# A change to a kernel

A Trainium2 kernel in Tile for eight cores. Each change is traced through the code before it is run; then its result is given, and at the end why.

## The inputs

From the reference program:

~~~python
kernel_name = 'mk_xattn_ffn_d1_seqx_r8_dc7007'
~~~

The reference program's inputs, by name, type and shape, before any split over the cores:

~~~text
x: bfloat16 [32, 64, 256]
ctx_2048: bfloat16 [32, 64, 256]
L0_xattn_Wq: bfloat16 [64, 64]
L0_xattn_bq: bfloat16 [64]
L0_xattn_Wk: bfloat16 [64, 64]
L0_xattn_bk: bfloat16 [64]
L0_xattn_Wv: bfloat16 [64, 64]
L0_xattn_bv: bfloat16 [64]
L0_xattn_Wo: bfloat16 [64, 64]
L0_xattn_bo: bfloat16 [64]
L0_ffn_w1: bfloat16 [704, 256]
L0_ffn_w2: bfloat16 [256, 704]
L0_ffn_w3: bfloat16 [704, 256]
~~~

## The kernel

This version passes the check below.

~~~python
import math
import ml_dtypes
import numpy as np
import concourse.bass as bass
import concourse.tile as tile
from concourse import mybir
F32 = mybir.dt.float32
BF16 = mybir.dt.bfloat16
F16 = mybir.dt.float16
ALU = mybir.AluOpType
ACTF = mybir.ActivationFunctionType
AX = mybir.AxisListType
NH, KC, T, C = 8, 8, 256, 64
HID = 704
HS = HID // 8
EPS = 1e-5
def input_shard_spec():
    ax = ("core_a", "core_b", "hbm")
    return {
        "x": (ax, None, None),
        "ctx_2048": (ax, None, None),
        "L0_ffn_w1": (ax, None),
        "L0_ffn_w3": (ax, None),
        "L0_ffn_w2": (None, ax),
    }
def _consts():
    inv = 1.0 / (10000.0 ** (np.arange(0, KC, 2, dtype=np.float32) / KC))
    ang = np.arange(T, dtype=np.float32)[None, :] * inv[:, None]
    cos, sin = np.cos(ang), np.sin(ang)
    r = np.arange(128) % 32
    f = r % 4
    qt = np.where((r < 16)[:, None], cos[f], sin[f])
    kt = np.where(((r // 8) % 2 == 0)[:, None], cos[f], sin[f])
    tabs = np.concatenate([qt, kt], axis=1).astype(np.float16)
    sel = np.zeros((2, 64, 256), np.float32)
    for h in range(NH):
        for rr in range(32):
            col = h * 32 + rr
            j = rr % 8
            for which in range(2):
                plain = (rr < 16) if which == 0 else ((rr // 8) % 2 == 0)
                if plain:
                    sel[which, h * 8 + j, col] = 1.0
                elif j < 4:
                    sel[which, h * 8 + j + 4, col] = -1.0
                else:
                    sel[which, h * 8 + j - 4, col] = 1.0
    pack = np.zeros((128, 1024), np.uint16)
    pack[0:64, 0:256] = sel[0].astype(ml_dtypes.bfloat16).view(np.uint16)
    pack[64:128, 0:256] = sel[1].astype(ml_dtypes.bfloat16).view(np.uint16)
    pack[:, 256:768] = tabs.view(np.uint16)
    pack[:, 768:896] = np.eye(128, dtype=np.float32).astype(ml_dtypes.bfloat16).view(np.uint16)
    pack[:, 896:1024] = np.eye(128, dtype=np.float16).view(np.uint16)
    return pack.view(ml_dtypes.bfloat16)
def kernel(tc, ins, outs):
    nc = tc.nc
    out = outs[0]
    pack_d = nc.inline_tensor(_consts(), "const_pack")
    ET = mybir.EngineType
    with (
        tc.sbuf_pool(name="cst", bufs=1) as cst,
        tc.sbuf_pool(name="wk", bufs=2) as wk,
        tc.sbuf_pool(name="pp", bufs=6) as ppool,
        tc.psum_pool(name="ps", bufs=1) as ps,
        tc.psum_pool(name="pj", bufs=2) as pjp,
        tc.psum_pool(name="pso", bufs=1) as pso,
        tc.psum_pool(name="pss", bufs=2) as pss,
    ):
        xs = cst.tile([128, 2, T], BF16, name="xs")
        cs = cst.tile([128, 2, T], BF16, name="cs")
        pack = cst.tile([128, 1024], BF16, name="pack")
        wqk = cst.tile([128, 64], BF16, name="wqk")
        wvo = cst.tile([64, 2, 64], BF16, name="wvo")
        bqk = cst.tile([128, 1], BF16, name="bqk")
        bvo = cst.tile([128, 2], BF16, name="bvo")
        w13 = cst.tile([HS, 2, 256], BF16, name="w13")
        w2s = cst.tile([128, 2, HS], BF16, name="w2s")
        wmine = cst.tile([128, 608], BF16, name="wmine")
        wall = cst.tile([128, 8, 608], BF16, name="wall")
        wsum = cst.tile([128, 4], F32, name="wsum")
        wsums = cst.tile([128, 8, 4], F32, name="wsums")
        every = [cst.tile([128, 8, T], BF16, name=f"every{p}") for p in range(2)]
        mine = [cst.tile([128, T], BF16, name=f"mine{p}") for p in range(2)]
        cc_ctx = tc.collective(
            replica_groups=[list(range(8))],
            shared_outs=[wsums[:], wall[:], every[0][:], every[1][:]],
            sems=4,
        )
        def col(n):
            return ins[f"L0_xattn_{n}"][:].rearrange("(a b) -> a b", b=1)
        sel = pack[:, 0:256]
        tabs = pack[:, 256:768].bitcast(F16).rearrange("q (a t) -> q a t", a=2)
        idb = pack[:, 768:896]
        idh = pack[:, 896:1024].bitcast(F16)
        mhalf = cst.tile([128, 1], F32, name="mhalf")
        phalf = cst.tile([128, 1], F32, name="phalf")
        ones = cst.tile([128, 128], F32, name="ones")
        scr = cst.tile([128, 1], F32, name="scr")
        wrm = cst.tile([128, 512], BF16, name="wrm")
        v9 = [cst.tile([128, 2, NH, 9], BF16, name=f"v9_{b}") for b in range(4)]
        woT = cst.tile([128, 128], F16, name="woT")
        poall = pso.tile([128, 2, 2, NH, 9], F32, name="poall")
        wqs = cst.tile([128, 256], F16, name="wqs")
        wks = cst.tile([128, 256], BF16, name="wks")
        wvT = cst.tile([128, 64], BF16, name="wvT")
        bias = cst.tile([128, 4], F32, name="bias")
        bo2 = cst.tile([128, 1], F32, name="bo2")
        wm = cst.tile([128, 3], F32, name="wm")
        wsc = cst.tile([128, 3], F32, name="wsc")
        xn = [cst.tile([128, T], F16, name=f"xn{p}") for p in range(2)]
        on = [cst.tile([128, 2, 128], F16, name=f"on{p}") for p in range(2)]
        S2 = (EPS / 127.0) ** 2
        def loads():
            nc.sync.dma_start(out=xs[:], in_=ins["x"].rearrange("(p a) c t -> (a c) p t", a=2))
            nc.scalar.dma_start(out=pack[:, 0:768], in_=pack_d[:, 0:768])
            nc.sync.dma_start(out=wqk[0:64, :], in_=ins["L0_xattn_Wq"][:, :])
            nc.sync.dma_start(out=cs[:], in_=ins["ctx_2048"].rearrange("(p a) c t -> (a c) p t", a=2))
            nc.sync.dma_start(out=bqk[0:64, :], in_=col("bq"))
            nc.sync.dma_start(out=w13[:, 0, :], in_=ins["L0_ffn_w1"][:, :])
            nc.sync.dma_start(out=w13[:, 1, :], in_=ins["L0_ffn_w3"][:, :])
            nc.sync.dma_start(out=w2s[:], in_=ins["L0_ffn_w2"].rearrange("(k q) h -> q k h", q=128))
            nc.sync.dma_start(out=pack[:, 768:1024], in_=pack_d[:, 768:1024])
            nc.sync.dma_start(out=wvo[:, 0, :], in_=ins["L0_xattn_Wv"][:, :])
            nc.sync.dma_start(out=wvo[:, 1, :], in_=ins["L0_xattn_Wo"][:, :])
            nc.gpsimd.dma_start(out=wqk[64:128, :], in_=ins["L0_xattn_Wk"][:, :])
            nc.gpsimd.dma_start(out=bqk[64:128, :], in_=col("bk"))
        def loads2():
            for i, n in enumerate(("bv", "bo")):
                for d in range(2):
                    nc.gpsimd.dma_start(out=bvo[d * 64 : d * 64 + 64, i : i + 1], in_=col(n))
        def fills():
            nc.vector.memset(wrm[:], 0.0)
            nc.vector.memset(mhalf[:], -0.5)
            nc.vector.memset(phalf[:], 0.5)
            nc.scalar.activation(out=scr[:], in_=mhalf[:], func=ACTF.Exp)
            nc.vector.memset(ones[:], 1.0)
            nc.vector.memset(wsum[:], 0.0)
            for b in range(4):
                nc.vector.memset(v9[b][:], 1.0)
            nc.vector.memset(wmine[:], 0.0)
            nc.vector.memset(woT[:], 0.0)
        def ln_stats(src, nm):
            st = wk.tile([128, 6], F32, name="st" + nm)
            mv = wk.tile([128, 2], F32, name="mv" + nm)
            nc.vector.bn_stats(out=st[:], in_=src)
            nc.vector.bn_aggr(out=mv[:], in_=st[:])
            return mv
        def ln1_a(p):
            mv = ln_stats(xs[:, p, :], "1")
            ve = wk.tile([128, 1], F32, name="ve1")
            rs = wk.tile([128, 1], F32, name="rs1")
            nc.vector.tensor_scalar(out=ve[:], in0=mv[:, 1:2], scalar1=EPS, scalar2=None, op0=ALU.add)
            nc.gpsimd.tensor_tensor(out=rs[:], in0=ve[:], in1=mhalf[:], op=ALU.pow)
            return mv, rs
        def ln1_b(p, mv, rs, eng):
            eng.tensor_scalar(out=xn[p][:], in0=xs[:, p, :], scalar1=mv[:, 0:1], scalar2=rs[:], op0=ALU.subtract, op1=ALU.mult)
        def warm(dst, n):
            for _ in range(n):
                nc.tensor.matmul(dst, lhsT=wrm[:, 0:128], rhs=wrm[:, 0 : dst.shape[-1]], start=True, stop=True)
        def prep_w(which):
            w = slice(which * 64, which * 64 + 64)
            pq = pjp.tile([128, 256], F32, name="pq", tag="j")
            for d in range(2):
                nc.tensor.matmul(pq[d * 64 : d * 64 + 64, :], lhsT=wqk[w, :], rhs=sel[w, :], start=True, stop=True)
            nc.scalar.activation(out=(wks if which else wqs)[:], in_=pq[:], func=ACTF.Copy)
        def prep_b():
            pb = [ps.tile([128, 2], F32, name="pb0", tag="m")[:], poall[:, 0, 0, 0, 0:2]]
            for which in range(2):
                w = slice(which * 64, which * 64 + 64)
                for j in range(2):
                    nc.tensor.matmul(pb[which][:, j : 1 + j], lhsT=sel[w, j * 128 : j * 128 + 128], rhs=bqk[w, :], start=True, stop=True)
                nc.vector.tensor_copy(out=bias[:, which * 2 : which * 2 + 2], in_=pb[which])
        def prep_vo():
            pvo = ps.tile([128, 512], F32, name="pvo", tag="m")
            for d in range(2):
                nc.tensor.matmul(pvo[d * 64 : d * 64 + 64, 0:64], lhsT=wvo[:, 0, :], rhs=idb[0:64, 0:64], start=True, stop=True)
                nc.tensor.matmul(pvo[d * 64 : d * 64 + 64, 64:128], lhsT=wvo[:, 1, :], rhs=idb[0:64, 0:64], start=True, stop=True)
            nc.vector.tensor_copy(out=wvT[:], in_=pvo[:, 0:64])
            for d in range(2):
                s = slice(d * 64, d * 64 + 64)
                nc.vector.tensor_copy(out=woT[s, s], in_=pvo[s, 64:128])
        def prep_bo():
            pbo = ps.tile([128, 512], F32, name="pbo", tag="m")
            nc.tensor.matmul(pbo[:, 0:1], lhsT=woT[:], rhs=bvo[:, 0:1], start=True, stop=True)
            nc.vector.tensor_tensor(out=bo2[:], in0=pbo[:, 0:1], in1=bvo[:, 1:2], op=ALU.add)
        strips = [[[cst.tile([128, 2, T], F16, name=f"st{p}{w}{j}") for j in range(2)] for w in range(2)] for p in range(2)]
        def rope_mm(b, which, j):
            p, a = b // 2, b % 2
            s = slice(a * 64, a * 64 + 64)
            pj = pjp.tile([128, T], F32, name="pj", tag="j")
            src = cs[s, p, :] if which else xn[p][s, :]
            nc.tensor.matmul(pj[:], lhsT=(wks if which else wqs)[s, j * 128 : j * 128 + 128], rhs=src, start=True, stop=True)
            def finish():
                nc.vector.scalar_tensor_tensor(
                    out=strips[p][which][j][:, a], in0=pj[:], scalar=bias[:, which * 2 + j : which * 2 + j + 1],
                    in1=tabs[:, which, :], op0=ALU.add, op1=ALU.mult,
                )
            return finish
        def rope(b, which, j):
            rope_mm(b, which, j)()
        def rope2(p, which, j):
            fs = [rope_mm(2 * p + a, which, j) for a in range(2)]
            for f in fs:
                f()
        def vproj(b):
            p, a = b // 2, b % 2
            s = slice(a * 64, a * 64 + 64)
            pv = ps.tile([128, 2, 64], F32, name="pv", tag="m")
            for st in range(2):
                nc.tensor.matmul(pv[:, st, :], lhsT=cs[s, p, st * 128 : st * 128 + 128], rhs=wvT[s, :], start=True, stop=True)
            nc.vector.tensor_copy(
                out=v9[b][:, :, :, 0:8].rearrange("q a h c -> q (a h) c"),
                in_=pv[:].rearrange("q a (h c) -> q (a h) c", c=8),
            )
        pS, pe = {}, {}
        def scores(e):
            b, hp = e // 4, e % 4
            pS[e] = pss.tile([128, 2, 2, T], F32, name="pS", tag="s")
            for st in range(2):
                for hh in range(2):
                    h = hp * 2 + hh
                    j, r = h // 4, slice((h % 4) * 32, (h % 4) * 32 + 32)
                    nc.tensor.matmul(
                        pS[e][:, hh, st, :], lhsT=strips[b // 2][1][j][r, b % 2, st * 128 : st * 128 + 128],
                        rhs=strips[b // 2][0][j][r, b % 2, :], start=True, stop=True, tile_position=((h % 4) * 32, 0),
                    )
        def expo(e):
            pe[e] = ppool.tile([128, 2, 2, T], BF16, name="pe")
            nc.scalar.activation(out=pe[e][:], in_=pS[e][:], func=ACTF.Exp, scale=1.0 / math.sqrt(KC))
        def pv_mm(e):
            b, hp = e // 4, e % 4
            for hh in range(2):
                h = hp * 2 + hh
                for tt in range(2):
                    for st in range(2):
                        nc.tensor.matmul(
                            poall[:, b % 2, tt, h, :], lhsT=pe[e][:, hh, st, tt * 128 : tt * 128 + 128],
                            rhs=v9[b][:, st, h, :], start=st == 0, stop=st == 1,
                        )
        def normalise(b):
            p, a = b // 2, b % 2
            po = poall[:, a]
            rd = wk.tile([128, 16], F32, name="rd")
            nc.vector.reciprocal(out=rd[:], in_=po.rearrange("q a h c -> q (a h) c")[:, :, 8])
            for tt in range(2):
                nc.vector.tensor_tensor(
                    out=on[p][:, tt, a * 64 : a * 64 + 64].rearrange("q (h c) -> q h c", c=8),
                    in0=po[:, tt, :, 0:8],
                    in1=rd[:, tt * 8 : tt * 8 + 8].unsqueeze(2).broadcast_to([128, 8, 8]), op=ALU.mult,
                )
        def absmax(dst, src):
            nc.vector.tensor_reduce(out=dst, in_=src, axis=AX.X, op=ALU.max, apply_absolute_value=True)
        class Ffn:
            def __init__(f, p, aux):
                f.p, f.aux = p, aux
                def t(n, w, dt=F32, np_=128):
                    return cst.tile([np_, w], dt, name=f"{n}_{p}")
                f.oT = t("oT", T, F16)
                f.x1, f.xc, f.xq = t("x1", T), t("xc", T), t("xq", T, F16)
                f.ve, f.se, f.rse, f.am, f.ac, f.ra, f.isx = (t(n, 1) for n in ("ve", "se", "rse", "am", "ac", "ra", "isx"))
                f.c0, f.c1, f.rc, f.ec, f.t0, f.t1, f.rh, f.c2 = (t(n, 1) for n in ("c0", "c1", "rc", "ec", "t0", "t1", "rh", "c2"))
                f.xqT = cst.tile([128, 2, 128], BF16, name=f"xqT_{p}")
                f.g, f.mg = t("g", HID), t("mg", 2)
                f.th = [t(f"th{ch}", 352) for ch in range(2)]
                f.hq = t("hq", HID, F16)
                f.hqT = cst.tile([HS, 8, 128], BF16, name=f"hqT_{p}")
                f.p13, f.pth = {}, {}
            def o_tr(f, pool, tag):
                f.pt = pool.tile([128, 2, 128], F16, name="ptO", tag=tag)
                for tt in range(2):
                    nc.tensor.transpose(f.pt[:, tt, :], on[f.p][:, tt, :], idh)
            def o_evac(f, act):
                src = f.pt[:].rearrange("q a b -> q (a b)")
                if act:
                    nc.scalar.activation(out=f.oT[:], in_=src, func=ACTF.Copy)
                else:
                    nc.vector.tensor_copy(out=f.oT[:], in_=src)
            def proj(f):
                f.px = pjp.tile([128, T], F32, name="px", tag="j")
                nc.tensor.matmul(f.px[:], lhsT=woT[:], rhs=f.oT[:], start=True, stop=True)
            def norm_a(f):
                nc.vector.scalar_tensor_tensor(out=f.x1[:], in0=f.px[:], scalar=bo2[:], in1=xs[:, f.p, :], op0=ALU.add, op1=ALU.add)
                mv = ln_stats(f.x1[:], "2")
                nc.vector.tensor_scalar(out=f.ve[:], in0=mv[:, 1:2], scalar1=EPS, scalar2=S2, op0=ALU.add, op1=ALU.mult)
                nc.gpsimd.tensor_tensor(out=f.se[:], in0=f.ve[:], in1=phalf[:], op=ALU.pow)
                f.aux.tensor_scalar(out=f.xc[:], in0=f.x1[:], scalar1=mv[:, 0:1], scalar2=None, op0=ALU.subtract)
            def norm_b(f):
                absmax(f.am[:], f.xc[:])
                nc.vector.tensor_scalar(out=f.ac[:], in0=f.am[:], scalar1=1.0 / 127.0, scalar2=f.se[:], op0=ALU.mult, op1=ALU.max)
                nc.vector.reciprocal(out=f.ra[:], in_=f.ac[:])
                f.aux.tensor_scalar(out=f.xq[:], in0=f.xc[:], scalar1=f.ra[:], scalar2=1536.0, op0=ALU.mult, op1=ALU.add)
                nc.vector.reciprocal(out=f.rse[:], in_=f.se[:])
                nc.gpsimd.tensor_scalar(out=f.isx[:], in0=f.ac[:], scalar1=f.rse[:], scalar2=EPS / 127.0, op0=ALU.mult, op1=ALU.mult)
                nc.gpsimd.tensor_tensor(out=f.c0[:], in0=f.isx[:], in1=wm[:, 0:1], op=ALU.mult)
                nc.gpsimd.tensor_tensor(out=f.c1[:], in0=f.isx[:], in1=wm[:, 1:2], op=ALU.mult)
            def x_tr(f):
                f.ptx = ps.tile([128, 2, 128], F16, name="ptx", tag="m")
                for dk in range(2):
                    nc.tensor.transpose(f.ptx[:, dk, :], f.xq[:, dk * 128 : dk * 128 + 128], idh)
            def x_evac(f):
                nc.vector.tensor_scalar(out=f.xqT[:], in0=f.ptx[:], scalar1=-1536.0, scalar2=None, op0=ALU.add)
            def bounds(f):
                nc.vector.reciprocal(out=f.rc[:], in_=f.c1[:])
                nc.gpsimd.tensor_scalar(out=f.ec[:], in0=f.rc[:], scalar1=EPS / 127.0, scalar2=None, op0=ALU.mult)
            def mm1(f, ch, which):
                if ch not in f.p13:
                    f.p13[ch] = pss.tile([128, 2, 512], F32, name=f"p13_{ch}", tag="s")
                for dk in range(2):
                    o = which * 176 + dk * 88
                    nc.tensor.matmul(
                        f.p13[ch][:, which, 0:352], lhsT=f.xqT[:, dk, :], rhs=wall[:, ch * 4 : ch * 4 + 4, o : o + 88],
                        start=dk == 0, stop=dk == 1,
                    )
            def silu(f, ch):
                nc.scalar.activation(out=f.th[ch][:], in_=f.p13[ch][:, 0, 0:352], func=ACTF.Silu, scale=f.c0[:])
            def gate(f, ch):
                nc.vector.tensor_tensor(out=f.g[:, ch * 352 : ch * 352 + 352], in0=f.th[ch][:], in1=f.p13[ch][:, 1, 0:352], op=ALU.mult)
            def gmax(f, ch):
                absmax(f.mg[:, ch : ch + 1], f.g[:, ch * 352 : ch * 352 + 352])
            def scale_a(f):
                nc.vector.tensor_scalar(out=f.t0[:], in0=f.mg[:, 0:1], scalar1=1.0 / 127.0, scalar2=f.ec[:], op0=ALU.mult, op1=ALU.max)
            def scale_b(f):
                nc.vector.tensor_scalar(out=f.t1[:], in0=f.mg[:, 1:2], scalar1=1.0 / 127.0, scalar2=f.t0[:], op0=ALU.mult, op1=ALU.max)
                nc.vector.reciprocal(out=f.rh[:], in_=f.t1[:])
            def hquant(f, ch, act):
                o = slice(ch * 352, ch * 352 + 352)
                if act:
                    nc.scalar.activation(out=f.hq[:, o], in_=f.g[:, o], func=ACTF.Copy, scale=f.rh[:], bias=1536.0)
                else:
                    nc.vector.tensor_scalar(out=f.hq[:, o], in0=f.g[:, o], scalar1=f.rh[:], scalar2=1536.0, op0=ALU.mult, op1=ALU.add)
            def c2s(f):
                nc.gpsimd.tensor_tensor(out=f.t0[:], in0=f.t1[:], in1=f.c1[:], op=ALU.mult)
                nc.gpsimd.tensor_tensor(out=f.c2[:], in0=f.t0[:], in1=wm[:, 2:3], op=ALU.mult)
            def h_tr(f, ch):
                f.pth[ch] = pjp.tile([HS, 4, 128], F16, name="pth", tag="j")
                for k in range(4):
                    kk = ch * 4 + k
                    nc.tensor.transpose(f.pth[ch][:, k, :], f.hq[:, kk * HS : kk * HS + HS], idh)
            def h_evac(f, ch, act):
                dst = f.hqT[:, ch * 4 : ch * 4 + 4, :]
                if act:
                    nc.scalar.activation(out=dst, in_=f.pth[ch][:], func=ACTF.Copy, bias=-1536.0)
                else:
                    nc.vector.tensor_scalar(out=dst, in0=f.pth[ch][:], scalar1=-1536.0, scalar2=None, op0=ALU.add)
            def mm2(f, ch):
                if ch == 0:
                    f.py = ps.tile([128, T], F32, name="py", tag="m")
                for k in range(ch * 4, ch * 4 + 4):
                    nc.tensor.matmul(f.py[:], lhsT=f.hqT[:, k, :], rhs=wall[0:HS, k, 352:608], start=k == 0, stop=k == 7)
            def out(f):
                nc.vector.scalar_tensor_tensor(out=mine[f.p][:], in0=f.py[:], scalar=f.c2[:], in1=f.x1[:], op0=ALU.mult, op1=ALU.add)
        def wsum_local(cc):
            junk = wk.tile([128, 256], BF16, name="junk")
            for i in range(2):
                nc.scalar.activation(out=junk[0:HS, :], in_=w13[:, i, :], func=ACTF.Abs, accum_out=wsum[0:HS, i : i + 1])
            nc.scalar.activation(out=junk[:, 0:176], in_=w2s[:].rearrange("q a b -> q (a b)"), func=ACTF.Abs, accum_out=wsum[:, 2:3])
            inc = cc.remote_dma_broadcast_einops(wsums[:], wsum[:], remote_sem=cc.sems[0], repeat="R p f -> S p R f")
            cc.wait_inc(cc.sems[0], inc, acquire=[wsums[:]])
        def wquant(cc):
            pw = ps.tile([128, 512], F32, name="pw", tag="m")
            nc.tensor.matmul(pw[:, 0:32], lhsT=ones[:], rhs=wsums[:].rearrange("q r f -> q (r f)"), start=True, stop=True)
            wt = wk.tile([128, 3], F32, name="wt")
            nc.vector.tensor_reduce(out=wt[:], in_=pw[:, 0:32].rearrange("q (r f) -> q f r", f=4)[:, 0:3, :], axis=AX.X, op=ALU.add)
            nc.vector.tensor_scalar(out=wm[:], in0=wt[:], scalar1=1.0 / (HID * 256), scalar2=EPS, op0=ALU.mult, op1=ALU.max)
            nc.vector.reciprocal(out=wsc[:], in_=wm[:])
            yield
            for i in range(2):
                nc.gpsimd.tensor_scalar(out=w13[:, i, :], in0=w13[:, i, :], scalar1=wsc[0:HS, i : i + 1], scalar2=192.0, op0=ALU.mult, op1=ALU.add)
            f2 = w2s[:].rearrange("q a b -> q (a b)")
            nc.gpsimd.tensor_scalar(out=f2, in0=f2, scalar1=wsc[:, 2:3], scalar2=192.0, op0=ALU.mult, op1=ALU.add)
            yield
            f13 = w13[:].rearrange("q a b -> q (a b)")
            nc.vector.tensor_scalar(out=f13, in0=f13, scalar1=193.0, scalar2=191.0, op0=ALU.min, op1=ALU.max)
            nc.vector.tensor_scalar(out=f2, in0=f2, scalar1=193.0, scalar2=191.0, op0=ALU.min, op1=ALU.max)
            yield
            pt = ps.tile([128, 1024], BF16, name="ptw", tag="m")
            for i in range(2):
                for dk in range(2):
                    o = i * 176 + dk * 88
                    nc.tensor.transpose(pt[:, o : o + 88], w13[:, i, dk * 128 : dk * 128 + 128], idb[0:HS, 0:HS])
            for dk in range(2):
                nc.tensor.transpose(pt[0:HS, 352 + dk * 128 : 352 + dk * 128 + 128], w2s[:, dk, :], idb)
            nc.vector.tensor_scalar(out=wmine[:, 0:352], in0=pt[:, 0:352], scalar1=-192.0, scalar2=None, op0=ALU.add)
            nc.vector.tensor_scalar(out=wmine[0:HS, 352:608], in0=pt[0:HS, 352:608], scalar1=-192.0, scalar2=None, op0=ALU.add)
            inc = cc.remote_dma_broadcast_einops(wall[:], wmine[:], remote_sem=cc.sems[1], repeat="R p f -> S p R f")
            cc.wait_inc(cc.sems[1], inc, acquire=[wall[:]])
            yield
        def gather(cc, p):
            inc = cc.remote_dma_broadcast_einops(every[p][:], mine[p][:], remote_sem=cc.sems[2 + p], repeat="R p f -> S p R f")
            cc.wait_inc(cc.sems[2 + p], inc, acquire=[every[p][:]])
            dst = out.rearrange("(r p a) c t -> p (a c) r t", p=2, a=2)
            nc.sync.dma_start(out=dst[p], in_=every[p][:])
        with cc_ctx as cc, tc.manual_schedule(engines={ET.PE, ET.Activation, ET.DVE, ET.Pool, ET.SP}):
            loads()
            fills()
            wd = pss.tile([128, 512], F32, name="pw0", tag="s")[:]
            wh = wd[:, 0:256]
            warm(wd, 6)
            st0 = ln1_a(0)
            loads2()
            prep_w(0)
            warm(wh, 2)
            prep_w(1)
            ln1_b(0, *st0, nc.vector)
            warm(wh, 1)
            prep_b()
            q0 = rope_mm(0, 0, 0)
            warm(wh, 1)
            k0 = rope_mm(0, 1, 0)
            q0()
            k0()
            warm(wd, 2)
            q1 = rope_mm(0, 0, 1)
            warm(wd, 1)
            scores(0)
            scores(1)
            k1 = rope_mm(0, 1, 1)
            q1()
            k1()
            wsum_local(cc)
            expo(0)
            expo(1)
            prep_vo()
            vproj(0)
            rope(1, 0, 0)
            rope(1, 1, 0)
            wq = wquant(cc)
            f0 = Ffn(0, nc.gpsimd)
            f1 = Ffn(1, nc.vector)
            def ln1():
                ln1_b(1, *ln1_a(1), nc.gpsimd)
            R = lambda *a: (lambda: rope(*a))
            R2 = lambda *a: (lambda: rope2(*a))
            WQ = lambda: next(wq)
            V = lambda b: (lambda: vproj(b))
            N = lambda b: (lambda: normalise(b))
            P = lambda e: (lambda: pv_mm(e))
            side = {
                0: [P(0), R(1, 0, 1), R(1, 1, 1)],
                1: [P(1), ln1, V(1)],
                2: [P(2), R2(1, 1, 0)],
                3: [P(3), WQ],
                4: [P(4), N(0), R2(1, 0, 0), WQ],
                5: [P(5), prep_bo, R2(1, 1, 1), WQ],
                6: [P(6), WQ, V(2)],
                7: [P(7), R2(1, 0, 1)],
                8: [P(8), N(1), V(3)],
                9: [P(9), lambda: f0.o_tr(ps, "m"), lambda: f0.o_evac(False)],
                10: [P(10), f0.proj],
                11: [P(11), f0.norm_a],
                12: [P(12), N(2), f0.norm_b],
                13: [P(13)],
                14: [P(14), f0.x_tr, f0.x_evac, f0.bounds, lambda: f0.mm1(0, 0), lambda: f0.mm1(0, 1)],
                15: [],
            }
            for e in range(16):
                if e + 2 < 16:
                    scores(e + 2)
                    expo(e + 2)
                for f in side[e]:
                    f()
            pv_mm(15)
            f0.mm1(1, 0)
            normalise(3)
            f1.o_tr(ps, "m")
            f0.mm1(1, 1)
            f1.o_evac(True)
            f1.proj()
            f0.silu(0)
            f0.silu(1)
            f1.norm_a()
            f0.gate(0)
            f1.norm_b()
            f1.x_tr()
            f0.gate(1)
            f1.x_evac()
            f0.gmax(0)
            f0.gmax(1)
            f1.mm1(0, 0)
            f1.mm1(0, 1)
            f1.mm1(1, 0)
            f1.mm1(1, 1)
            f0.scale_a()
            f0.scale_b()
            f1.silu(0)
            f0.hquant(0, False)
            f0.c2s()
            f0.h_tr(0)
            f1.bounds()
            f1.gate(0)
            f1.silu(1)
            f0.hquant(1, True)
            f0.h_tr(1)
            f1.gmax(0)
            f1.gate(1)
            f0.h_evac(0, True)
            f0.h_evac(1, True)
            f1.gmax(1)
            f1.scale_a()
            f1.scale_b()
            f0.mm2(0)
            f0.mm2(1)
            f1.hquant(0, False)
            f1.hquant(1, True)
            f1.c2s()
            f0.out()
            gather(cc, 0)
            f1.h_tr(0)
            f1.h_tr(1)
            f1.h_evac(0, False)
            f1.h_evac(1, True)
            f1.mm2(0)
            f1.mm2(1)
            f1.out()
            gather(cc, 1)
~~~

## The check

Each version is built for the chip and then run in the instruction-level simulator with its race detector on. The run must end, and the outputs must be finite and agree with the reference within bounds. A version can fail by a data race, a semaphore race, a deadlock, NaN or inf, wrong values, a read of memory that it has not written, or a refusal by the build. The simulator fills memory that was never written with NaN and refuses most reads of bytes that still belong to an earlier tile. Tile gives a tile its slot at its first write; tiles of one tag take their slots in the order in which the code first writes them, while other ready work may be reordered; a deadlock over slots is found when the kernel is built.

## Change 1, to the kernel above

~~~diff
--- before.py
+++ after.py
@@ -409,12 +409,11 @@
             k0 = rope_mm(0, 1, 0)
             q0()
             k0()
-            warm(wd, 2)
+            warm(wd, 1)
             q1 = rope_mm(0, 0, 1)
-            warm(wd, 1)
+            k1 = rope_mm(0, 1, 1)
             scores(0)
             scores(1)
-            k1 = rope_mm(0, 1, 1)
             q1()
             k1()
             wsum_local(cc)
@@ -436,22 +435,22 @@
             N = lambda b: (lambda: normalise(b))
             P = lambda e: (lambda: pv_mm(e))
             side = {
-                0: [P(0), R(1, 0, 1), R(1, 1, 1)],
-                1: [P(1), ln1, V(1)],
-                2: [P(2), R2(1, 1, 0)],
-                3: [P(3), WQ],
-                4: [P(4), N(0), R2(1, 0, 0), WQ],
-                5: [P(5), prep_bo, R2(1, 1, 1), WQ],
-                6: [P(6), WQ, V(2)],
-                7: [P(7), R2(1, 0, 1)],
-                8: [P(8), N(1), V(3)],
-                9: [P(9), lambda: f0.o_tr(ps, "m"), lambda: f0.o_evac(False)],
-                10: [P(10), f0.proj],
-                11: [P(11), f0.norm_a],
-                12: [P(12), N(2), f0.norm_b],
-                13: [P(13)],
-                14: [P(14), f0.x_tr, f0.x_evac, f0.bounds, lambda: f0.mm1(0, 0), lambda: f0.mm1(0, 1)],
-                15: [],
+                0: [],
+                1: [P(0), R(1, 0, 1), R(1, 1, 1)],
+                2: [P(1), ln1, V(1)],
+                3: [P(2), R2(1, 1, 0)],
+                4: [P(3), R2(1, 1, 1)],
+                5: [P(4), N(0), R2(1, 0, 0)],
+                6: [P(5), WQ],
+                7: [P(6), R2(1, 0, 1), WQ],
+                8: [P(7), WQ, prep_bo, V(2)],
+                9: [P(8), N(1), V(3), lambda: f0.o_tr(ps, "m")],
+                10: [P(9), lambda: f0.o_evac(False), f0.proj, WQ],
+                11: [P(10), f0.norm_a],
+                12: [P(11), f0.norm_b],
+                13: [P(12), N(2), f0.x_tr, f0.x_evac, f0.bounds],
+                14: [P(13)],
+                15: [P(14), lambda: f0.mm1(0, 0), lambda: f0.mm1(0, 1), lambda: P(15)()],
             }
             for e in range(16):
                 if e + 2 < 16:
@@ -459,17 +458,17 @@
                     expo(e + 2)
                 for f in side[e]:
                     f()
-            pv_mm(15)
+            nc.scalar.activation(out=scr[:], in_=mhalf[:], func=ACTF.Silu)
             f0.mm1(1, 0)
             normalise(3)
             f1.o_tr(ps, "m")
             f0.mm1(1, 1)
-            f1.o_evac(True)
+            f1.o_evac(False)
             f1.proj()
             f0.silu(0)
             f0.silu(1)
+            f0.gate(0)
             f1.norm_a()
-            f0.gate(0)
             f1.norm_b()
             f1.x_tr()
             f0.gate(1)
~~~

### Trace

**Step 1. The diff, hunk by hunk.**
Hunk 1: `warm(wd, 2)` becomes `warm(wd, 1)`, the second `warm(wd, 1)` goes, and `k1 = rope_mm(0, 1, 1)` moves before `scores(0)`. It touches tag "j" (2 slots), tag "s" (2 slots of two banks), and the dead tile `pw0`.
Hunk 2: the `side` table. P(e) moves one trip later, to trip e+1, except P(15), which stays last. The ropes, the `WQ` calls, `prep_bo`, V, N and the f0 stages move. It touches tags "m" (1 slot), "j" and "s", plus `poall`, the `pe` pool (6 slots), `wm`, `wall` and semaphore `cc.sems[1]`.
Hunk 3: the trailing `pv_mm(15)` goes (now in trip 15), and a Silu activation from `mhalf` into `scr` is added. `f1.o_evac(True)` becomes False, and `f0.gate(0)` moves before `f1.norm_a()`.

**Step 2. Hunk 1, tag "j".** Could two pending rope tiles plus a third block the queue? q0 and k0 take the two "j" slots, and `q0()` and `k0()` read them before q1 is first written. Then q1 and k1 take the two slots, and nothing with tag "j" is written until `q1()` and `k1()` have read them. The scores use tag "s". The next "j" tile is the rope(1, 0, 0) one, after both reads.

**Step 3. Hunk 1, tag "s".** `pw0` holds one slot, `scores(0)` the other, and `scores(1)` needs the slot of `pw0`. The last write to `pw0` is now the single `warm(wd, 1)`, placed before q1. No later line uses `wd` or `wh`, so the slot is free. `scores(2)` in trip 0 needs the slot of pS[0], which `expo(0)` reads before the loop.
Inputs: scores 0 and 1 are heads 0 to 3, so j = 0, from `q0()` and `k0()`. `scores(2)` is heads 4 and 5, so j = 1, and `q1()` and `k1()` stand before the loop.

**Step 4. Are the strips written before each score?** Trip e issues `scores(e + 2)` before its side list.
- Batch 1, j 0: `scores(4)` in trip 2; rope(1, *, 0) stands before the loop.
- Batch 1, j 1: `scores(6)` in trip 4; both ropes are in trip 1.
- Batch 2, j 0: `scores(8)` in trip 6; `R2(1, 1, 0)` is in trip 3 and `R2(1, 0, 0)` in trip 5, which is close but earlier.
- Batch 2, j 1: `scores(10)` in trip 8; `R2(1, 1, 1)` is in trip 4 and `R2(1, 0, 1)` in trip 7.
- Batch 3: `rope2` writes both a = 0 and a = 1, so `scores(12)` in trip 10 is covered.
`R2(1, 0, 0)` reads xn[1], written by `ln1` in trip 2. All four p = 1 strips and all four batch 1 strips are present exactly once.

**Step 5. The `pe` pool with P delayed.** Trip e writes pe[e+2] and later reads pe[e-1]. Slot reuse needs pe[e-4] finished, and P(e-4) ran in trip e-3. In trip 4, pe[6] takes the slot of pe[0], which P(0) read in trip 1. In trip 13, pe[15] needs pe[9], read in trip 10. Six slots suffice.

**Step 6. V and N against P.** V(1) is in trip 2 and P(4) in trip 5. V(2) is in trip 8 and P(8) in trip 9. V(3) is in trip 9 and P(12) in trip 13.
`poall` has two halves by b % 2. N(0) in trip 5 comes after P(3) of trip 4 and before P(8) of trip 9 overwrites half 0. N(1) in trip 9 follows P(7) of trip 8 and precedes P(12) of trip 13. N(2) in trip 13 follows P(11) of trip 12, and no later batch uses half 0. `normalise(3)` follows P(15), which ends trip 15.
P(4), P(8) and P(12) run before the N of the preceding batch and write the other half of the same bank. Does start=True there harm the data? The Trainium skill's PSUM page says that `first_mm` clears bits over the bank and not data, so the finished sums stay. Each st pair is adjacent, so no clear falls between start and accumulate. Engine overlap on the bank is within one tile, whose accesses are serialised by bank.

**Step 7. Tag "m", one slot.** Does any tile start while the previous one awaits a later read? The suspicious pair is `f0.o_tr` in trip 9 and `f0.o_evac(False)` in trip 10. Between them stand scores(12) (tag "s"), expo(12) and P(9) (`poall`). None takes "m". V(3) stands before `o_tr` and its copy is complete in order. Then `WQ` in trip 10 takes ptw after `o_evac`.
Trip 8: stage 3 takes no PSUM, pbo is read by the bo2 instruction, and then pv. Trip 6: stage 1 takes pw and reduces it at once. Trip 13: ptx is written and evacuated adjacently. No forward wait appears.

**Step 8. The `WQ` count and its consumers.** `next(wq)` runs in trips 6, 7, 8 and 10: four calls against four yields, so all stages run, with no StopIteration. Stage 1 writes `wm`, whose first reader is `norm_b` in trip 12. Stage 4 broadcasts `wmine` and executes `cc.wait_inc(cc.sems[1], inc, acquire=[wall[:]])` in trip 10. The first reader of `wall` is `mm1(0, 0)` in trip 15. The wait travels with its broadcast, each core sends before it waits, and the order is the same on all cores. The semaphores of wsums and the gathers are others. The engine that holds the wait is not visible, but any in-order engine only stalls until peers reach the same trip, and their sends need nothing from after that trip.

**Step 9. f0 stages.** `o_tr` in trip 9 reads on[0], which N(0) and N(1) completed; N(1) is earlier in the same list. `proj` in trip 10 writes px in "j", and `norm_a` in trip 11 reads it, with no "j" tile between. `bo2` comes from `prep_bo` in trip 8. `norm_b` is in trip 12, `x_tr` reads xq in trip 13, and `bounds` reads c1 from `norm_b`. `mm1(0, *)` reads xqT from trip 13.
p13_0 in "s" needs pS[14] released, and `expo(14)` was in trip 12. p13_1 needs pS[15], read in trip 13. P(15) after the mm1 calls uses only `poall`. `lambda: P(15)()` calls the inner lambda, so `pv_mm(15)` really runs once.

**Step 10. Hunk 3.** The added activation reads `mhalf`, filled in `fills`, and writes `scr`, which nothing reads. Both are [128, 1] F32 in SBUF, as in the earlier Exp line. It comes after `expo(15)`, so no Exp follows it.
`o_evac(False)` is a DVE copy from an F16 PSUM tile to F16 SBUF. The skill's PSUM page allows reads of any dtype from PSUM on VectorE. oT is then read by `f1.proj`.
`f0.gate(0)` reads th[0] from `silu(0)`, issued before it, and p13_0 filled in trip 15. Its neighbour `f1.norm_a` shares no buffer with it. The first `f1.mm1(0, 0)` still follows `gate(0)` and `gate(1)`, so slots in "s" free in order. The ptO of f1 takes "m" after ptx was evacuated in trip 13, and ptx of f1 follows `o_evac`.

**Step 11. Weighing.** Every moved reader still has its writer earlier in the code, and every slot reuse points backward. The riskiest new access is the "m" tile of `f0.o_tr`, held open across trips 9 and 10; it is closed by `lambda: f0.o_evac(False)` standing before that trip's `WQ`. A second narrow point is `R2(1, 0, 0)` in trip 5 for `scores(8)` in trip 6. The arithmetic is unchanged. The forecast is that the version passes; what remains open is the unseen placement of the wait.

Verdict before the run: it passes the check (chance of passing: 92 in 100).

### Result

The version passed the check.

## Why change 1 passed

A near version deadlocked:

~~~text
concourse.bass_interp.DeadlockException: Deadlock detected!
Tile pv_548 (needed by I-549, InstMatmult from kernel.py::210) is waiting for a slot of tag 'm' of pool 'ps' (bufs=1); all of that tag's slots are held by ptO_545.
If the tiles on a line above must be live at the same time, raise bufs= for their tag or give some of them another tag.
Core 0, ins I-550, InstMatmult from kernel.py::210 deadlocked waiting for instruction I-549, InstMatmult from kernel.py::210 to start in instruction I-550
Core 0, ins I-551, InstTensorCopy from kernel.py::211 deadlocked waiting for instruction I-549, InstMatmult from kernel.py::210 to complete in instruction I-551
[cut]
~~~

From that version to this one:

~~~diff
--- before.py
+++ after.py
@@ -441,9 +441,9 @@
                 3: [P(2), R2(1, 1, 0)],
                 4: [P(3), R2(1, 1, 1)],
-                5: [P(4), N(0), WQ],
-                6: [P(5), R2(1, 0, 0), WQ],
-                7: [P(6), R2(1, 0, 1), V(2)],
-                8: [P(7), WQ, prep_bo],
-                9: [P(8), N(1), lambda: f0.o_tr(ps, "m"), V(3)],
+                5: [P(4), N(0), R2(1, 0, 0)],
+                6: [P(5), WQ],
+                7: [P(6), R2(1, 0, 1), WQ],
+                8: [P(7), WQ, prep_bo, V(2)],
+                9: [P(8), N(1), V(3), lambda: f0.o_tr(ps, "m")],
                 10: [P(9), lambda: f0.o_evac(False), f0.proj, WQ],
                 11: [P(10), f0.norm_a],
~~~

The easiest place to break is tag "m" of pool "ps", which has `bufs=1`. `f0.o_tr(ps, "m")` writes ptO in trip 9, but its reader, `f0.o_evac(False)`, stands only in trip 10. Any "m" tile first written between them would need a slot that cannot yet be free.

The near version had that order: `lambda: f0.o_tr(ps, "m"), V(3)`. Its message says pv_548 waits for a slot of tag 'm' "held by ptO_545". I-551, the InstTensorCopy that evacuates pv, waits for matmul I-549. `o_evac(False)`, also a DVE copy, comes later in the code. Under `tc.manual_schedule` it likely sits behind I-551, which closes the cycle. The message as shown is cut before it names that last link.

The diff also moves `WQ`, `V(2)` and `R2(1, 0, 0)`. The near version had `R2(1, 0, 0)` in trip 6, after the `scores(8)` that reads its strip, which is a separate fault that the message does not report.

This version writes `V(3), lambda: f0.o_tr(ps, "m")`, so pv is copied out before ptO takes the slot. Between `o_tr` and `o_evac` only `scores(12)` (tag "s"), `expo(12)` and P(9) (`poall`) remain. The trip 10 `WQ`, which takes ptw in "m", follows `o_evac`. The deciding rule, first writes of one tag in code order with one slot, comes from the stated Tile behaviour and the message.

On a chip. No chip run of this version is shown, and a pass in the simulator leaves that open.

The trace in hindsight. The forecast was right. Step 7 decided it: it singled out the `o_tr` and `o_evac` pair and listed what stands between them.

Step 8 is false where it says stage 4 "executes `cc.wait_inc(cc.sems[1], inc, acquire=[wall[:]])`" and speaks of "The engine that holds the wait". By default the call only declares the coming count and holds no engine. This core's later accesses of `wall` wait, the first being `mm1(0, 0)` in trip 15. Step 11 carried the same point as an open doubt, "the unseen placement of the wait"; the settled rule closes it, and the pass agrees. Step 8 is also false where it calls `norm_b` in trip 12 the first reader of `wm`: stage 1 itself reads it in `nc.vector.reciprocal(out=wsc[:], in_=wm[:])`, right after the write, so the order is still sound. The other recounted numbers hold.

To carry over. When a side table is reshuffled so that a tile of a one-slot tag is written in one trip and read in the next, list every tile of that tag first written between the two, including those later in the same trip's list.
